# A change to a kernel

A Trainium2 kernel in Tile. Each change is traced through the code before it is run; then its result is given, and at the end why.

## The inputs

The reference program's inputs, by name, type and shape:

~~~text
x: float32 [8, 2048, 64]
adj: float32 [2048, 2048]
L0_gnn_H: float32 [2048, 64]
L0_gnn_W: float32 [64, 64]
L0_gnn_W_ind: float32 [64, 64]
L0_gnn_a_node: float32 [64]
L0_gnn_a_gn: float32 [64]
L0_gnn_a_ge: float32 [64]
L0_gnn_fcW: float32 [64, 128]
L0_gnn_fcb: float32 [128]
L0_gnn_av: float32 [128]
L1_gnn_W: float32 [64, 64]
L2_gnn_node_embeddings: float32 [2048, 16]
L2_gnn_weights_pool: float32 [16, 4, 64, 64]
L2_gnn_bias_pool: float32 [16, 64]
L3_gnn_intervention_value: float32 [1, 64]
L3_gnn_W1: float32 [64, 128]
L3_gnn_b1: float32 [64]
L3_gnn_W2: float32 [64, 64]
L3_gnn_b2: float32 [64]
~~~

## The kernel

This version passes the check below. Parts that the changes do not touch are left out, as marked.

~~~python
from contextlib import ExitStack
import concourse.bass as bass
import concourse.tile as tile
from concourse import mybir
from concourse.masks import make_identity, make_upper_triangular
from concourse._compat import with_exitstack
F32 = mybir.dt.float32
F32R = mybir.dt.float32r
BF16 = mybir.dt.bfloat16
I32 = mybir.dt.int32
U32 = mybir.dt.uint32
U8 = mybir.dt.uint8
# ... lines 13 to 15 left out
PSUM = bass.MemoryType.PSUM
# ... lines 17 to 48 left out
):
    nc = tc.nc
    B, N, F = out.shape
    E = h_nt.shape[2]
    D = emb.shape[1]
    P = 128
    NT = N // P
    NP = B // 2
    C = 512
# ... lines 58 to 112 left out
    def split(pool, src, tag, bufs, shape, eng=nc.vector, pin=False):
# ... lines 114 to 141 left out
    va = va_scope.enter_context(tc.tile_pool(name="va", bufs=1))
# ... lines 143 to 147 left out
    def staged(name):
        return va.tile([P, JT, P], F32, tag="x", name=name, bufs=2)
# ... lines 150 to 189 left out
        slot = hy.tile([P, P], BF16, tag="slot", name="slot", bufs=2)
# ... lines 191 to 208 left out
    pending = []
    def later(n, f):
        pending.append([n, f])
    soon = []
    def after(n, f, *more):
        soon.append([n, lambda: (f(), after(*more) if more else None)])
    def tick():
        for e in pending + soon:
            e[0] -= 1
        while pending and pending[0][0] <= 0:
            pending.pop(0)[1]()
        for e in [e for e in soon if e[0] <= 0]:
            soon.remove(e)
            e[1]()
# ... lines 223 to 228 left out
    def parts(p, c):
        part[c] = split(va, xc.pop((p, c)), f"v{c}", 1, [P, JT, P], nc.gpsimd, p == 0)
    def products():
# ... lines 232 to 244 left out
        def inverses():
# ... lines 246 to 256 left out
            for c in range(NCH):
# ... lines 258 to 261 left out
                row = va.tile([P, C], F32, tag="ut", name="inv", bufs=2)
# ... lines 263 to 266 left out
        for p in range(NP):
            for g in range(2):
# ... lines 269 to 272 left out
                for t in range(NT):
                    for i in range(2):
                        for c in own:
# ... lines 276 to 279 left out
                            tick()
# ... lines 281 to 294 left out
                for c in own:
                    ut = va.tile([P, C], F32, tag="ut", name="ut", bufs=2)
# ... lines 297 to 301 left out
    def fill(n):
        for _ in range(n):
            if next(filler, None) == "wait":
                tick()
# ... lines 306 to 311 left out
    with tc.tile_pool(name="pa_ps", bufs=1, space=PSUM) as pps:
# ... lines 313 to 326 left out
        def fetch_xt(t):
            if t < NT:
                if t % (2 * XB) < XB:
                    xt[t] = xs.tile([P, NP, P], F32, tag="xt", name="xt", bufs=XB)
                else:
                    xt[t] = va.tile([P, NP, P], F32, tag=("v2h", "v2l", "v3h", "v3l")[t % XB], name="xt", bufs=1)
# ... lines 333 to 411 left out
        slot = pa.tile([P, NT, E], BF16, name="slot")
# ... lines 413 to 579 left out
    with ExitStack() as pb_scope:
        pps = pb_scope.enter_context(tc.tile_pool(name="pb_ps", bufs=1, space=PSUM))
        places["small"] = lambda shape, name: pps.tile(shape, F32, tag="mm", name=name, bufs=3)
        pl = pb_scope.enter_context(tc.tile_pool(name="pl", bufs=1))
# ... lines 584 to 605 left out
        tiles = [*range(NT - 2), NT - 1, NT - 2]
        now = begin(0)
        slots(tiles[1], pps, "mm", 3)
        for k, t in enumerate(tiles):
            S, both, ohs, R, co = now
            acc = pl.tile([P, B, F], F32, tag="acc", name="acc", bufs=2)
            for s in range(S):
# ... lines 613 to 630 left out
                if s == 0:
                    nc.vector.tensor_tensor(acc, y, cb, ALU.mult)
                else:
                    nc.vector.tensor_tensor(y, y, cb, ALU.mult)
                    nc.gpsimd.tensor_tensor(acc, acc, y, ALU.add)
            nc.gpsimd.indirect_dma_start(
                out=gs_hbm[:], out_offset=bass.IndirectOffsetOnAxis(ap=order[:, t:t + 1], axis=0),
                in_=acc.rearrange("p b f -> p (b f)"), in_offset=None,
# ... lines 639 to 642 left out
    lp = lp_scope.enter_context(tc.tile_pool(name="l1", bufs=1))
    mp = mix_scope.enter_context(tc.tile_pool(name="mix", bufs=1, side="right"))
    lps_scope = ExitStack()
    lps = lps_scope.enter_context(tc.tile_pool(name="l1_ps", bufs=1, space=PSUM))
    bd_w1 = on_diagonal(lp.tile([P, P], F32, name="bd_w1"), w1_t)
    w1_m = lp.tile([P, 1], F32, name="w1_m")
    centre(bd_w1, w1_m)
    bp = lp.tile([D, F], F32, name="bp")
# ... lines 651 to 753 left out
    def l1_parts(p, c):
# ... lines 755 to 761 left out
        def cast():
            part[p, c] = split(va, y, f"v{c}", 1, [P, JT, P], pin=True)
# ... lines 764 to 768 left out
    def l1_end(p, c, ut, x1):
# ... lines 770 to 772 left out
        r = lp.tile([P, JT, P], F32, tag="r", name="r", bufs=2)
# ... lines 774 to 782 left out
        after(4, add_up, 6, *normalized(lp, r, dst, True, end))
# ... lines 784 to 789 left out
    def layer1(p):
        for g in range(2):
            own = (2 * g, 2 * g + 1)
            ug = None
            for t in range(NT):
                while (p, t // JT) not in part:
# ... lines 796 to 799 left out
                for i in range(2):
                    for c in own:
# ... lines 802 to 805 left out
                        tick()
                        yield
                if g == 1 and p + 1 < NP and t % JT == JT - 1:
                    l1_parts(p + 1, t // JT)
            for k, c in enumerate(own):
                ut = va.tile([P, C], F32, tag="ut", name="ut", bufs=2)
                pin(nc.scalar.copy(ut, u[c]))
                later(6 + 8 * k, lambda p=p, c=c, ut=ut, x1=l1_load(p, c): l1_end(p, c, ut, x1))
    def all_pairs():
        yield from remaining
        for p in range(NP):
            yield from layer1(p)
    remaining = filler
    filler = all_pairs()
    mix_load(0)
    mix_load(1)
    fill(24)
    mix_ind(0)
    fill(12)
    mix_g(0)
    fill(4)
    for i in range(steps + 1):
        k = 9 if i > NCH else 8
        if i < steps:
            mix_scores(i)
            fill(k)
        if i > 0:
            mix_end(i - 1)
            fill(k)
        if i + 1 < steps:
            mix_load(i + 2)
            mix_ind(i + 1)
            mix_g(i + 1)
            fill(k)
        if i < steps:
            mix_weigh(i)
            fill(k)
    while len(stored) < steps:
        fill(1)
    mix_scope.close()
    xnp = ctx.enter_context(tc.tile_pool(name="xnp", bufs=1, side="right"))
    xn += [xnp.tile([P, NT, P], F32, name=f"xn{p}") for p in range(NP)]
    def flat_x(name):
        return staged(name).rearrange("p t f -> p (t f)")
    ap_scope = ExitStack()
    ap_ = ap_scope.enter_context(tc.tile_pool(name="apt", bufs=1))
    el = ap_.tile([P, N], F32R, name="el")
    er = {}
    def make_er(c, et):
        er[c] = ap_.tile([P, C], F32R, tag="er", name="er", bufs=2)
        nc.scalar.copy(er[c], et)
        nc.vector.tensor_tensor(er[c][F:P, :], et[F:P, :], er[c][F:P, :], ALU.subtract)
    def load_emb(c, et):
        nc.sync.dma_start(et, emb_4[:, cols(c)])
        return et
    ets = [load_emb(c, xn[NP - 1][:, wide(c), :].rearrange("p t f -> p (t f)")) for c in range(NCH)]
    def make_el(c):
        et = ets[c]
        nc.scalar.copy(el[:, cols(c)], et)
        for r in (slice(32, 64), slice(96, 128)):
            nc.vector.tensor_tensor(el[r, cols(c)], et[r, :], el[r, cols(c)], ALU.subtract)
        if c == 0:
            make_er(0, et)
        pb = lps.tile([P, JT, F], F32, tag="mm", name="pb", bufs=4)
        for j in range(JT):
            mm(pb[:, j, :], lhsT=et[0:D, cols(j, P)], rhs=bp, start=True, stop=True)
        bias = va.tile([P, JT, F], F32, tag="ut", name="bias", bufs=2)
        nc.scalar.copy(bias, pb)
        nc.sync.dma_start(bias_hbm[:, wide(c), :], bias)
    fill(32)
    for c in range(NCH):
        make_el(c)
        fill(16)
        if c == 1:
            room.append(True)
            load_xn()
    norms = staged("emb").rearrange("p t f -> p (t f)")[:, 0:NT * D].rearrange("p (t d) -> p t d", d=D)
    nc.sync.dma_start(norms, emb.rearrange("(t p) d -> p t d", p=P))
    nc.vector.tensor_tensor(norms, norms, norms, ALU.mult)
    nrm = ap_.tile([P, NT], F32, name="nrm")
    nc.vector.tensor_reduce(nrm, norms, AX.X, ALU.add)
    nc.vector.tensor_reduce(wrong[:, 5:6], nrm, AX.X, ALU.max)
# ... lines 888 to 895 stand in the diff
    accs, raws = {}, {}
    def apt_tile(c, t):
        s = lps.tile([P, C], F32, tag="mm", name="s", bufs=4)
        mm(s, lhsT=el[:, cols(t, P)], rhs=er[c], start=True, stop=True)
        pt = va.tile([P, C], F32, tag=("v0h", "v0l", "v1h", "v1l")[t % 4], name="pt", bufs=1)
# ... lines 901 to 907 stand in the diff
        return pt
    def apt_end(c):
        sums = lps.tile([P, C], F32, tag="mm", name="sums", bufs=4)
        mm(sums, lhsT=ones, rhs=accs.pop(c), start=True, stop=True)
        rinv = lp.tile([P, C], F32, tag="ln_c", name="rinv", bufs=1)
        nc.vector.reciprocal(rinv, sums)
        for p in range(NP):
            raw = raws.pop((c, p))
            nc.gpsimd.tensor_tensor(raw, raw, rinv, ALU.mult)
            nc.sync.dma_start(u3_hbm[p][:, cols(c)], raw)
    order_ct = [(c, t) for c in range(NCH) for t in range(NT)]
    ahead = [apt_tile(*ct) for ct in order_ct[0:2]]
    for i, (c, t) in enumerate(order_ct):
        ahead += [apt_tile(*ct) for ct in order_ct[i + 2:i + 3]]
        pt = ahead.pop(0)
        if t == 0:
            ug = [pph.tile([P, 2, C], F32, tag="ph", name="ua", bufs=2) for _ in range(2)]
        for p in range(NP):
            mm(ug[p // 2][:, p % 2, :], lhsT=xn[p][:, t, :], rhs=pt, start=t == 0, stop=t == NT - 1)
            tick()
            tick()
            if t == NT - 1 and p % 2:
                for q in (p - 1, p):
                    raws[c, q] = flat_x("raw") if q < 2 else va.tile([P, C], F32, tag="ut", name="raw", bufs=2)
                    if q % 2:
                        nc.vector.tensor_copy(raws[c, q], ug[p // 2][:, q % 2, :])
                    else:
                        nc.scalar.copy(raws[c, q], ug[p // 2][:, q % 2, :])
        if c == 0:
            onto_diagonal(t, nc.vector, ALU.subtract)
        if t == 1 and c > 0:
            apt_end(c - 1)
        if t == 8 and c + 1 < NCH:
            make_er(c + 1, load_emb(c + 1, flat_x("et")))
        if t == 8 and c == 1:
            for k in (2, 3):
                x_parts(0, k)
    later(8, lambda: apt_end(NCH - 1))
    for k in (0, 1):
        x_parts(0, k)
    def out_t(hbm, c, src, eng):
        ut = va.tile([P, C], F32, tag="ut", name="ut", bufs=2)
        if eng is nc.scalar:
            nc.scalar.copy(ut, src)
        else:
            nc.vector.tensor_copy(ut, src)
        nc.sync.dma_start(hbm[:, cols(c)], ut)
        return ut
    ready = set()
    def natural(c, ut):
        pn = lps.tile([P, JT, P], F32, tag="mm", name="pn", bufs=4)
        for j in range(JT):
            transpose(pn[:, j, :], ut[:, cols(j, P)])
        x_part[c] = split(va, pn, f"v{c}", 1, [P, JT, P])
    def turned_x(p, c):
        pt = lps.tile([P, C], F32, tag="mm", name="pt", bufs=4)
        for j in range(JT):
            transpose(pt[:, cols(j, P)], xn[p][:, c * JT + j, :])
        out_t(xt_hbm[p], c, pt, nc.scalar)
        bias = l2.tile([P, JT, 1, F], F32, tag="bias", name="bias", bufs=1)
        nc.sync.dma_start(bias[:, :, 0, :], bias_hbm[:, wide(c), :])
        x4 = xn[p][:, wide(c), :].rearrange("p t (b f) -> p t b f", f=F)
        nc.gpsimd.tensor_tensor(x4, x4, bias.to_broadcast([P, JT, 2, F]), ALU.add)
    def supports():
        for p in range(NP):
            for k, hbm in ((1, u1_hbm), (2, u2_hbm)):
                chunks = [2, 3, 0, 1] if p == 0 and k == 1 else [*range(NCH)]
                uts = {}
                for g in range(2):
                    own = (2 * g, 2 * g + 1)
                    ug = pph.tile([P, 2, C], F32, tag="ph", name="u", bufs=2)
                    for q in chunks:
                        for t in range(q * JT, (q + 1) * JT):
                            for i in range(2):
                                for c in own:
                                    mm(
                                        ug[:, c % 2, :], lhsT=x_part[q][i][:, t % JT, :], rhs=adj_c(t, c),
                                        start=t == chunks[0] * JT and i == 0,
                                        stop=t == chunks[-1] * JT + JT - 1 and i == 1,
                                    )
                                    tick()
# ... lines 989 to 1003 left out
    def until(*what):
        while what not in ready:
# ... lines 1006 to 1010 left out
    l2 = l2_scope.enter_context(tc.tile_pool(name="l2", bufs=1))
# ... lines 1012 to 1056 left out
    def factor(c, h, w, bias):
# ... lines 1058 to 1061 left out
        if bias is not None:
            src = va.tile([P, JT, P], F32, tag="ut", name="src", bufs=2)
            nc.vector.tensor_tensor(src, pr, bias.to_broadcast([P, JT, P]), ALU.add)
        x_part[c] = split(va, src, f"v{c}", 1, [P, JT, P])
# ... lines 1066 to 1072 left out
    for p in range(NP):
        for c in range(NCH):
            r = staged("r").rearrange("p t (b f) -> p t b f", f=F)
            for b in range(2):
                a_z = xg[b]
                for j in range(JT):
                    e_b = emb_n[:, c * JT + j:c * JT + j + 1, :].to_broadcast([P, OH, D])
                    for k in range(2):
# ... lines 1081 to 1083 left out
                        tick()
# ... lines 1085 to 1097 left out
            layernorm(va, grouped(r3), grouped(xs), centred=True, small=l2, tag="x", bufs=2)
# ... lines 1099 to 1104 left out
    be, b2 = rows[:, 0:1, :], rows[:, 1:2, :]
# ... lines 1106 to 1128 left out
    def finish(p, c, h):
# ... lines 1130 to 1134 left out
        layernorm(va, grouped(r), grouped(r), centred=True, small=l2, tag="ut", bufs=2)
# ... lines 1136 to 1147 left out
    def check():
        t, k = checks.pop(0)
        ar = va.tile([P, C], F32R, tag="ut", name="ar", bufs=2)
# ... lines 1151 to 1180 left out
    for p in range(NP):
# ... lines 1182 to 1184 left out
        for step in range(STEPS):
            last = step == STEPS - 1
            w_v, bias = (bd_v, b1) if step == 0 else (bd_v2, b1s)
            for g in range(2):
# ... lines 1189 to 1191 left out
                for c in own:
                    mm(u[c], lhsT=w_v, rhs=h[c], start=True, stop=False)
                    tick()
# ... lines 1195 to 1200 left out
                for mine in ([[c] for c in own] if very_end else [own]):
                    for t in range(NT):
                        if checks and t in (2, 7, 12):
                            check()
                        for i in range(2):
                            for c in mine:
# ... lines 1207 to 1210 left out
                                tick()
# ... lines 1212 to 1228 left out
    while pending:
        tick()
# ... lines 1231 to 1259 left out
):
    nc = tc.nc
    B, N, F = x.shape
    E = h_en.shape[0]
    D = emb.shape[1]
    P = 128
    NT = N // P
    NP = B // 2
    C = 512
# ... lines 1269 to 1340 left out
    with ExitStack() as l0:
# ... lines 1342 to 1355 left out
        with ExitStack() as hy:
            keep = hy.enter_context(tc.tile_pool(name="keep", bufs=1))
            h_t, gn_b, c_t, half_ge, neg_ha, one_a = ([] for _ in range(6))
            with tc.tile_pool(name="pre", bufs=1) as pre, tc.tile_pool(
# ... lines 1360 to 1483 left out
            W = 2 * C
            with tc.tile_pool(name="edge", bufs=1) as ep, tc.tile_pool(
                name="edge_ps", bufs=2, space=PSUM
            ) as eps:
# ... lines 1488 to 1493 left out
                for p in range(NP):
                    for hf in range(N // W):
                        acc = eps.tile([P, W], F32, tag="acc", name=f"acc{p}_{hf}")
                        for e in range(E):
# ... lines 1498 to 1519 left out
                            for k in range(2):
                                nc.tensor.matmul(
                                    acc[:, cols(k)], lhsT=ident, rhs=v[:, cols(k)],
# ... lines 1523 to 1525 left out
                        nc.vector.tensor_scalar(g, acc, -1.0, None, op0=ALU.add)
# ... lines 1527 to 1550 left out
        with tc.tile_pool(name="deg_b", bufs=1) as dbp:
            inv_deg = dbp.tile([P, N], F32, name="inv_deg")
            with tc.tile_pool(name="deg", bufs=1) as dp, tc.tile_pool(
# ... lines 1554 to 1573 left out
            with tc.tile_pool(name="mix", bufs=1) as mp, tc.tile_pool(
# ... lines 1575 to 1608 left out
    with tc.tile_pool(name="l1", bufs=1) as lp, tc.tile_pool(name="l1_ps", bufs=1, space=PSUM) as lps:
        bd_w1 = on_diagonal(lp, w1_t, "bd_w1")
        for p in range(NP):
            y = lp.tile([P, NT, P], F32, tag="y", name=f"y{p}", bufs=2)
# ... lines 1613 to 1616 left out
            for c in range(NCH):
                ut = lp.tile([P, C], F32, tag="ut", name="ut", bufs=3)
# ... lines 1619 to 1622 left out
                r = lp.tile([P, JT, P], F32, tag="r", name="r", bufs=2)
# ... lines 1624 to 1629 left out
                layernorm(lp, grouped(r), grouped(xs))
    with tc.tile_pool(name="l2c", bufs=1) as cp:
# ... lines 1632 to 1634 left out
        with tc.tile_pool(name="apt", bufs=1) as ap_:
# ... lines 1636 to 1640 left out
            with tc.tile_pool(name="max_ps", bufs=1, space=PSUM) as xps:
# ... lines 1642 to 1668 left out
            with tc.tile_pool(name="apt_ps", bufs=1, space=PSUM) as aps:
                for c in range(NCH):
                    u = [aps.tile([P, C], F32, tag=f"u{p}", name=f"u{p}") for p in range(NP)]
                    acc = ap_.tile([P, C], F32, tag="acc", name="acc", bufs=2)
                    for t in range(NT):
# ... lines 1674 to 1680 left out
                        if t == 0:
                            nc.gpsimd.tensor_copy(acc, pt)
                        else:
                            nc.gpsimd.tensor_tensor(acc, acc, pt, ALU.add)
# ... lines 1685 to 1689 left out
                    nc.tensor.matmul(psum_row, lhsT=ones, rhs=acc, start=True, stop=True)
# ... lines 1691 to 1696 left out
        with tc.tile_pool(name="l2", bufs=1) as lp, tc.tile_pool(name="l2_ps", bufs=1, space=PSUM) as lps:
            OD = F * D
            wp = lp.tile([P, 2, OD], F32, name="wp")
# ... lines 1700 to 1704 left out
            for p in range(NP):
                u1n = lp.tile([P, NT, P], F32, tag="u1n", name=f"u1n{p}")
                u = product(lps, lambda t, p=p: xn[:, p, t, :])
                for c in range(NCH):
                    ut = lp.tile([P, C], F32, tag="ut", name="ut", bufs=1)
# ... lines 1710 to 1713 left out
                for c in range(NCH):
                    tiles = range(c * JT, (c + 1) * JT)
                    xs = xn[:, p, c * JT:(c + 1) * JT, :]
                    xg = [lp.tile([P, 2, C], F32, tag="xg", name=f"xg{b}", bufs=2) for b in range(2)]
# ... lines 1718 to 1727 left out
                    r = lp.tile([P, JT, 2, F], F32, tag="r", name="r", bufs=1)
                    for b in range(2):
                        for j in range(JT):
                            e_b = emb_n[:, c * JT + j:c * JT + j + 1, :].to_broadcast([P, OH, D])
                            for k in range(OD // C):
# ... lines 1733 to 1738 left out
                                pr = lp.tile([P, OH, D], F32, tag="pr", name="pr", bufs=2)
# ... lines 1740 to 1747 left out
                    layernorm(lp, grouped(r3), grouped(xs))
    STEPS = 3
    with tc.tile_pool(name="l3", bufs=1) as lp, tc.tile_pool(name="l3_ps", bufs=1, space=PSUM) as lps:
        bd_v = on_diagonal(lp, w31_t[0:F, :], "bd_v")
        bd_e = on_diagonal(lp, w31_t[F:2 * F, :], "bd_e")
        bd_2 = on_diagonal(lp, w32_t, "bd_2")
        b1 = column(lp, b31, "b1", 2)
        b2 = lp.tile([P, 1, P], F32, name="b2")
# ... lines 1756 to 1759 left out
        for p0 in range(0, NP, 2):
            v = {}
            for p in (p0, p0 + 1):
                v[p] = lp.tile([P, NT, P], F32, tag="v", name=f"v{p}", bufs=3)
# ... lines 1764 to 1766 left out
            for step in range(STEPS):
                last = step == STEPS - 1
                for p in (p0, p0 + 1):
                    old = v[p]
                    u = product(lps, lambda t, old=old: old[:, t, :])
                    if not last:
                        v[p] = lp.tile([P, NT, P], F32, tag="v", name=f"v{p}", bufs=3)
                    for c in range(NCH):
                        ts = slice(c * JT, (c + 1) * JT)
                        ut = lp.tile([P, C], F32, tag="ut", name="ut", bufs=2)
                        nc.scalar.copy(ut, u[c])
                        pt = to_rows(lps, "mm", 4, [old[:, t, :] for t in range(c * JT, (c + 1) * JT)])
                        vt = lp.tile([P, C], F32, tag="vt", name="vt", bufs=2)
# ... lines 1780 to 1783 left out
                        hh = lp.tile([P, C], F32, tag="hh", name="hh", bufs=2)
# ... lines 1785 to 1794 left out
                        r = lp.tile([P, JT, P], F32, tag="r", name="r", bufs=1)
                        nc.vector.tensor_tensor(r, po, b2w, ALU.add)
                        nc.gpsimd.tensor_tensor(r, r, xn[:, p, ts, :], ALU.add)
                        layernorm(lp, grouped(r), grouped(r))
# ... lines 1799 to 1821 left out
def kernel(**inputs):
# ... lines 1823 to 1828 left out
    B, N, F = a["x"].shape
# ... lines 1830 to 1892 left out
~~~

## The check

Each version is built for the chip and then run in the instruction-level simulator with its race detector on. The run must end, and the outputs must be finite and agree with the reference within bounds. A version can fail by a data race, a semaphore race, a deadlock, NaN or inf, wrong values, a read of memory that it has not written, or a refusal by the build. The simulator fills memory that was never written with NaN and refuses most reads of bytes that still belong to an earlier tile. Tile gives a tile its slot at its first write; tiles of one tag take their slots in the order in which the code first writes them, while other ready work may be reordered; a deadlock over slots is found when the kernel is built.

## Change 1, to the kernel above

~~~diff
--- before.py
+++ after.py
@@ -888,8 +888,6 @@
     nc.vector.tensor_scalar(wrong[:, 5:6], wrong[:, 5:6], SUM_LIMIT, None, op0=ALU.is_gt)
     for _ in filler:
         pass
-    while pending or soon:
-        tick()
     x_part = {}
     def x_parts(p, c):
         x_part[c] = split(va, xn[p][:, wide(c), :], f"v{c}", 1, [P, JT, P], nc.gpsimd)
@@ -901,7 +899,7 @@
         nc.scalar.activation(pt, s, AF.Exp)
         nc.vector.tensor_scalar(pt, pt, 1.0, None, op0=ALU.max)
         if t == 0:
-            accs[c] = lp.tile([P, C], F32, tag="r", name="acc", bufs=2)
+            accs[c] = lp.tile([P, C], F32, tag="r", name="acc", bufs=2) if c else va.tile([P, C], F32, tag="v2h", name="acc", bufs=1)
             nc.gpsimd.tensor_copy(accs[c], pt)
         else:
             nc.gpsimd.tensor_tensor(accs[c], accs[c], pt, ALU.add)
~~~

### Trace

1. Hunks, in order.
 - Hunk 1 removes `while pending or soon: tick()` after the filler is exhausted. Touched: the queues `pending` and `soon`, so the moment at which the last `l1_end` bodies are issued, with tags "r", "ut", "x", "mm" and the `xn` bytes those bodies feed.
 - Hunk 2 changes `accs[0]` from tag "r" of `lp` (bufs=2) to tag "v2h" of `va` (bufs=1). The shape stays [P, C] F32; c of 1, 2 and 3 stay on "r".

2. What is still queued when the filler ends? In the last group `own = (2, 3)`, so `later(6 + 8 * k, ...)` leaves counters 6 and 14. The generator yields nothing afterwards. Chunks 0 and 1 of that p were queued before group 1, whose 16 tiles give 16·2·2 = 64 ticks. The remaining queue is therefore at least `l1_end` for chunks 2 and 3.

3. Are those bodies issued at all? The apt loop calls `tick()` twice per p. `ug` has two tiles of two p each and the raw copies run over q up to 3, so NP = 4 and a trip of t gives 8 ticks. Tick 6 falls in t=0 after p=2's matmul: `l1_end` for chunk 2. Tick 14 falls in t=1: chunk 3. Their `after(4, add_up, 6, ...)` steps follow at ticks 10 and 16, then 18 and 24. The queue is served within the first pass, c=0.

4. Does any matmul read `xn[3]` before these bodies write it? `lhsT=xn[p][:, t, :]` reads chunk t // 4. Trips t=0..7 read chunks 0 and 1. Chunk 2 is first read at t=8, p=3, after 64 + 6 = 70 ticks; chunk 3 at t=12, after 102. The stages that remain after `add_up` have from tick 16 to 70, and from 24 to 102. The stage counts in `normalized` and the target `dst` are in lines left out. What is printed leaves 54 and 78 ticks, against printed gaps of 4 and 6. Once issued earlier in the code, write and read are tracked by Tile as a plain dependency.

5. `ets` also lies in `xn[NP - 1]`. `make_el(c)` reads each chunk before the filler loop, so the late bodies come after those reads in code order, as a tracked write after read.

6. Why "v2h", and who holds it? `parts` and `cast` split into `f"v{c}"`, and `xt` names "v2h" as a [P, NP, P] F32 tile: 4·128·4 = 2048 bytes. `accs[0]` is 512·4 = 2048 bytes, so the slot does not grow. The earlier holder, layer 1's chunk-2 part, is read by matmuls already issued by the generator; its release does not depend on the queued bodies.

7. When does the next "v2h" tile come? `accs[0]` lives from `apt_tile(0, 0)` to `apt_end(0)`, at i=17 (`t == 1 and c > 0`), where `accs.pop(0)` feeds `sums`. `x_parts(0, 2)` runs at c=1, t=8, i=24. The pt tiles use only v0h, v0l, v1h and v1l. No cycle: the new split waits on the `sums` matmul, which precedes it and needs nothing from it.

8. Tag "r": the two late r tiles are created at ticks 6 and 14. `accs[1]` is first written when `apt_tile(1, 0)` is called, at i=14, ticks 112 and after. The order is r2, r3, accs[1], accs[2]; accs[3] waits for `apt_end(1)` at i=33, before its own creation at i=46. No tile waits for a later one.

9. Tags "ut" and "x": ut for chunks 2 and 3 is consumed at ticks 6 and 14; the next "ut" tiles are raws at t=15. The x1 tiles were loaded when the lambda was made; the next "x" tile is `et` at t=8. Both come after `add_up`. `norms` was written before the filler loop and is read by the multiply and reduce there.

10. PSUM: s tiles take "mm" (bufs=4), at most three ahead, and each is freed by its Exp. The pt it writes waits for t−4's matmuls and GpSimd add, already issued. A layer-1 "mm" tile interleaved there waits on earlier "mm" tiles. `ug` accumulates in "ph", so an interleaved matmul does not clear its written-bits: the Trainium skill limits a first matmul's clearing to its own bank.

11. Operand legality: GpSimd copies pt to `accs[0]`, SBUF to SBUF, and `mm(sums, rhs=accs.pop(c))` still reads F32 SBUF. Nothing touches PSUM from GpSimd.

12. Weighing: no fault follows from the printed lines. The riskiest access is the matmul on `xn[3]` chunk 2 at t=8; the two `tick()` calls per p close it, by issuing the bodies from t=0. The left-out length of `normalized` is the remaining doubt and would give a read of unwritten or stale `xn`. The forecast is a pass.

Verdict before the run: it passes the check (chance of passing: 80 in 100).

### Result

The version passed the check. It also gave the right result on a Trainium2 chip.

## Why change 1 passed

A near version deadlocked:

~~~text
DeadlockException: Deadlock detected!
Tile r_4887 (needed by I-4903, InstTensorTensor from kernel.py::775) is waiting for a slot of tag 'r' (without tag= or offset=, a tile's tag is its name) of pool 'l1' (bufs=2); all of that tag's slots are held by acc_4839, r_4863.
If the tiles on a line above must be live at the same time, raise bufs= for their tag or give some of them another tag.
  line 1887, in kernel: with tile.TileContext(nc) as tc:
~~~

From that version to this one:

~~~diff
--- before.py
+++ after.py
@@ -900,5 +900,5 @@
         nc.vector.tensor_scalar(pt, pt, 1.0, None, op0=ALU.max)
         if t == 0:
-            accs[c] = lp.tile([P, C], F32, tag="r", name="acc", bufs=2)
+            accs[c] = lp.tile([P, C], F32, tag="r", name="acc", bufs=2) if c else va.tile([P, C], F32, tag="v2h", name="acc", bufs=1)
             nc.gpsimd.tensor_copy(accs[c], pt)
         else:
~~~

Removing `while pending or soon: tick()` leaves two layer-1 ends to be issued inside the apt loop, so their `r` tiles compete with `accs` for tag "r", bufs=2. That is where it could most easily break. `ahead` calls `apt_tile(0, 0)` before any of those ticks, so an `accs[0]` on "r" takes a slot first. It keeps it until `apt_end(0)`, after all 16 tiles of c=0.

The near version differs only in that line. Its message names `acc_4839` and `r_4863` as holders and `r_4887` as waiting. The likely cycle is that the matmuls on `xn[3]` chunk 2 need the result of the end that holds `r_4863`, the four pt tags need those matmuls, and the accumulator needs the later pt tiles. Why `r_4863` also stayed held depends on lines left out.

With `if c else va.tile(..., tag="v2h", ...)`, both late `r` tiles have "r" to themselves. `accs[1]` comes after them, at i=14. "v2h" is free of later claimants until `x_parts(0, 2)` at i=24, after `apt_end(0)` at i=17. The deciding rule, a slot given at first write and in code order per tag, comes from the stated check; the message reports the deadlock over those slots.

The trace in hindsight. The forecast was right. Step 8 decided it: both late `r` tiles precede `accs[1]` in "r", and `accs[3]` is created at i=46, after `apt_end(1)` at i=33. Step 7 closes the new slot: i=17 comes before i=24. 

Step 12 ranked the read of `xn[3]` chunk 2 as riskiest; the near version broke at the "r" slots instead, and the trace did not ask what `accs[0]` would do there. Steps 4 and 9 rested partly on left-out lines (`normalized`, `add_up`, `l1_load`), and step 10 on unseen matmuls of the late ends. The pass settles the doubt about the length of `normalized` for this schedule, and the chip run gave the right result.

To carry over. When a drain of deferred work is removed, list each tag that the deferred bodies share with the code they now run inside. Check that no long-lived tile takes a slot of that tag first while its release depends on those bodies.
